# A change to a kernel

A Trainium2 kernel in raw Bass. Each change is traced through the code before it is run; then its result is given, and at the end why.

## The inputs

From the reference program:

~~~python
kernel_name = 'mk_sandwich_d2_jaxref_r8_92eb59'
~~~

The reference program's inputs, by name, type and shape:

~~~text
L0_attn_resid: float32 [4, 512, 128]
L0_attn_W_Q: float32 [32, 128, 32]
L0_attn_W_K: float32 [32, 128, 32]
L0_attn_W_V: float32 [256, 128, 1]
L0_attn_W_O: float32 [256, 1, 128]
L0_attn_b_Q: float32 [32, 32]
L0_attn_b_K: float32 [32, 32]
L0_attn_b_V: float32 [256, 1]
L0_attn_virtual_k: float32 [16, 32, 32]
L0_attn_virtual_v: float32 [16, 256, 1]
L0_ffn_wqkv: float32 [2, 128, 1536]
L0_ffn_q_scale: float32 [2, 64]
L0_ffn_k_scale: float32 [2, 64]
L0_ffn_wo: float32 [2, 512, 128]
L0_ffn_ln_g: float32 [2, 128]
L0_ffn_ln_b: float32 [2, 128]
L0_ffn_w1: float32 [2, 128, 682]
L0_ffn_b1: float32 [2, 682]
L0_ffn_w2: float32 [2, 341, 128]
L0_ffn_b2: float32 [2, 128]
L1_attn_gamma: float32 [128]
L1_attn_beta: float32 [128]
L1_attn_Wq: float32 [128, 128]
L1_attn_Wk: float32 [128, 128]
L1_attn_Wv: float32 [128, 128]
L1_attn_Wr: float32 [128, 128]
L1_attn_u_bias: float32 [16, 8]
L1_attn_v_bias: float32 [16, 8]
L1_attn_Wo: float32 [128, 128]
L1_attn_bo: float32 [128]
L1_attn_rel_pos_emb: float32 [1251, 128]
L1_ffn_w_gate: int32 [384, 128]
L1_ffn_w_up: int32 [384, 128]
L1_ffn_w_down: int32 [128, 384]
~~~

## The kernel

This version passes the check below. Parts that the changes do not touch are left out, as marked.

~~~python
from contextlib import ExitStack
import numpy as np
import concourse.bass as bass
from concourse import mybir
ALU = mybir.AluOpType
ACT = mybir.ActivationFunctionType
AX = mybir.AxisListType
F32 = mybir.dt.float32
F32R = mybir.dt.float32r
BF16 = mybir.dt.bfloat16
I32 = mybir.dt.int32
P = 128
B, N, D = 4, 512, 128
# ... lines 14 to 17 left out
AH, AD, AR, AV = 32, 32, 8, 16
GH = P // AD
AG = AH // GH
KN = N + AV
PITCH = N + AV
NB = 2
# ... lines 24 to 34 left out
class Store:
# ... lines 36 to 41 left out
    def sems(self, *names):
        return [self.sem(n) for n in names]
def clear(nc, sems):
    nums = sorted(s.num for s in sems)
    starts = [n for n in nums if n - 1 not in nums]
    ends = [n + 1 for n in nums if n + 1 not in nums]
    for first, end in zip(starts, ends):
        nc.all_engine_barrier(sems_to_clear=range(first, end))
def causal_attention(nc, X, zd, sd, ps, c, d):
    with ExitStack() as ctx:
# ... lines 52 to 60 left out
        with ExitStack() as ctx0:
# ... lines 62 to 66 left out
            st = s0.sb("st", [P, TT, 6])
            mv = s0.sb("mv", [P, TT, 2])
            rstd = s0.sb("rstd", [P, TT])
            names = (x_in, w_in, m_in, stats, stats_done, pow_done, xn_done, xt_done, xt_used, zeroed, vv_in, x0_done,
                     v_ready, v_done) = s0.sems(
                *"x_in w_in m_in stats stats_done pow_done xn_done xt_done xt_used zeroed vv_in x0_done v_ready v_done".split())
            with nc.Block() as block:
                @block.sync
# ... lines 75 to 84 left out
                @block.gpsimd
# ... lines 86 to 89 left out
                @block.vector
                def _(v):
                    v.wait_ge(x_in, 16)
                    for t in range(TT):
                        nc.vector.bn_stats(st[:, t, :], X[:, t, :]).then_inc(stats, 1)
                    v.wait_ge(stats, TT)
                    for t in range(TT):
                        nc.vector.bn_aggr(mv[:, t, :], st[:, t, :]).then_inc(stats, 1)
                    v.wait_ge(stats, 2 * TT)
                    nc.vector.tensor_scalar(mv[:, :, 1], mv[:, :, 1], EPS, None, ALU.add).then_inc(stats_done, 1)
                    v.wait_ge(pow_done, 1)
                    for t in range(TT):
                        if t >= 2:
                            v.wait_ge(xt_done, t - 1)
                        nc.vector.tensor_scalar(xn[:, t % 2, :], X[:, t, :], mv[:, t, 0:1], rstd[:, t:t + 1],
                                                ALU.subtract, ALU.mult).then_inc(xn_done, 1)
                    v.wait_ge(w_in, 32)
                    for n in range(TT + B):
                        v.wait_ge(v_ready, n + 1)
                        if n < TT:
                            r = P - AV if n % NT == NT - 1 else P
                            nc.vector.tensor_tensor(V[0:r, n // NT, n % NT, :], ps[0:r, 4 + n % 2, 0:AH * AR], bv[0:r],
                                                    ALU.add).then_inc(v_done, 1)
                        else:
                            for h in range(GH):
                                r = slice(32 * h, 32 * h + 32)
                                cols = slice(AR * h, AR * h + AR)
                                nc.vector.tensor_tensor(
                                    V0[r, n - TT], ps[r, 4 + n % 2, 0:AH * AR].rearrange("p (g c) -> p g c", g=AG)[:, :, cols],
                                    bv[r].rearrange("p (g c) -> p g c", g=AG)[:, :, cols], ALU.add).then_inc(v_done, 1)
                @block.tensor
                def _(pe):
                    for t in range(TT):
                        pe.wait_ge(xn_done, t + 1)
                        if t >= 4:
                            pe.wait_ge(xt_used, t - 3)
                        nc.tensor.transpose(ps[:, t % 4, 0:P], xn[:, t % 2, :], c["ident"][:]).then_inc(xt_done, 1)
                    pe.wait_ge(w_in, 32)
                    pe.wait_ge(xt_used, TT)
                    pe.wait_ge(x0_done, B)
                    for n in range(TT + B):
                        if n >= 2:
                            pe.wait_ge(v_done, n - 1 if n - 2 < TT else TT + GH * (n - 1 - TT))
                        if n < TT:
                            r = P - AV if n % NT == NT - 1 else P
                            nc.tensor.matmul(ps[0:r, 4 + n % 2, 0:AH * AR], xnT[:, P * n + AV:P * n + AV + r], wv[:],
                                             start=True, stop=True).then_inc(v_ready, 1)
                        else:
                            lhs = x0[:, n - TT].rearrange("p h k -> p (h k)")
                            nc.tensor.matmul(ps[:, 4 + n % 2, 0:AH * AR], lhs, wv[:],
                                             start=True, stop=True).then_inc(v_ready, 1)
                @block.scalar
                def _(act):
                    act.wait_ge(zeroed, 1)
                    for t in range(TT):
                        act.wait_ge(xt_done, t + 1)
                        if t % NT == 0:
                            first = ps[:, t % 4, 0:AV].rearrange("p (o k) -> p o k", o=1).to_broadcast([P, GH, AV])
                            nc.scalar.copy(x0[:, t // NT, :, 0:AV], first).then_inc(x0_done, 1)
                        nc.scalar.copy(xnT[:, P * t:P * t + P], ps[:, t % 4, 0:P]).then_inc(xt_used, 1)
            clear(nc, names)
        attention_groups(nc, s, zd, sd, ps, c, d, xnT, V, V0, own, W, bias, vk, mask)
def attention_groups(nc, s, zd, sd, ps, c, d, xnT, V, V0, own, W, bias, vk, mask):
    STEPS = AG * B // NB
    U = NB * GH
    UNITS = STEPS * U
    SLOTS = 2 * GH
    SW = 32
    SCALE = AD ** -0.5
    Qst = [s.sb(f"Qst{i}", [P, GH, NB, N], F32R) for i in range(2)]
    Kst = [s.sb(f"Kst{i}", [P, GH, NB, KN], F32R) for i in range(2)]
    qh = s.sb("qh", [P, NB, N], F32R)
    ql = s.sb("ql", [P, NB, N], F32R)
    kh = s.sb("kh", [P, NB, KN], F32R)
    kl = s.sb("kl", [P, NB, KN], F32R)
    rot = s.sb("rot", [P, 4, N])
    Pm = s.sb("Pm", [P, 2, NT, PITCH])
    PT = s.sb("PT", [P, SLOTS, 10, P])
    P0 = s.sb("P0", [P, 2, NT, GH * 32])
    P0T = s.sb("P0T", [P, N])
    Vm = s.sb("Vm", [P, 2, NT, GH * SW])
    V0m = s.sb("V0m", [P, 2, GH * SW])
    zs = s.sb("zs", [P, 2, N])
# ... lines 173 to 182 stand in the diff
    PJ, O, SA, SC, TB = 0, 1, 2, 4, 5
    S_of = {3: 0, 2: 528, 1: 1024, 0: 1296}
    S = ps[:, SA:SC + 1, :].rearrange("p a n -> p (a n)")
    width = lambda qt: P * (qt + 1) + AV
    TBANK = [[(qt, 0) for qt in range(NT)], [(qt, 1) for qt in range(1, NT)], [(2, 2), (3, 2), (3, 3)]]
    KEYS = ((0, 4), (4, 7), (7, 9), (9, 10))
    PARTS = ((0, (1, 0)), (1, (3, 2)))
    buf = lambda st: st // 2 % 2
    filled = lambda st: STK * (st // 2 + 1)
    loaded = lambda st: 48 * (st // 4 + 1)
    with nc.Block() as block:
        @block.sync
        def _(sp):
            def weights(g):
                if g >= 2:
                    sp.wait_ge(stt_done, 8 * (2 * g - 2))
                    sp.wait_ge(lo_done, 4 * (2 * g - 2))
                k = g % 2
# ... lines 201 to 219 stand in the diff
                for h in range(GH):
                    r = GH * AR * g + AR * h
                    sp.dma_start(zd[b, r:r + AR, :], zs[SW * h:SW * h + AR, bb % 2, :]).then_inc(z_out[bb % 2], 16)
                    sp.dma_start(sd[b, GH * g + h:GH * g + h + 1, :], zs[SW * h + AR:SW * h + AR + 1, bb % 2, :])\
                        .then_inc(z_out[bb % 2], 16)
            weights(0)
# ... lines 226 to 238 stand in the diff
                store(bb)
            for k in range(2):
                sp.wait_ge(z_out[k], 16 * 2 * GH * STEPS)
        @block.gpsimd
        def _(pool):
            def add_pair(st, m):
                k = 4 * st + m
                pool.wait_ge(stt_done, 2 * k + 2)
                half = rot[:, 2 * (m % 2), :]
                nc.gpsimd.tensor_tensor(half, half, rot[:, 2 * (m % 2) + 1, :], ALU.add).then_inc(added, 1)
            def split_lo(st, m):
                k = 4 * st + m
# ... lines 251 to 257 stand in the diff
                    ins = nc.gpsimd.tensor_tensor(kl[:, m // 2, N:KN], vk[:, buf(st), :], kh[:, m // 2, N:KN].bitcast(F32),
                                                  ALU.subtract)
                ins.then_inc(lo_done, 1)
            def first_keys(u):
                bb, h = u // GH, u % GH
                pool.wait_ge(exp_done, 4 * u + 4)
                if h == 0 and bb >= 2:
                    pool.wait_ge(p0_tr, bb - 1)
                nc.gpsimd.tensor_copy(P0[:, bb % 2, :, 32 * h:32 * h + AV], Pm[:, u % 2, :, 0:AV]).then_inc(p0_done, 1)
            for j, pad in enumerate((P0, Vm, V0m)):
                nc.gpsimd.memset(pad[:], 0.0).then_inc(pad_done, 1)
                pool.wait_ge(pad_done, j + 1)
            for m in range(4):
                add_pair(0, m)
                split_lo(0, m)
            for k in range(UNITS):
                st = k // U + 1
                if k % 2 == 1 and st < STEPS:
                    add_pair(st, k % U // 2)
                first_keys(k)
                if k % 2 == 1 and st < STEPS:
                    split_lo(st, k % U // 2)
        @block.tensor
        def _(pe):
            def project(st, n):
                k = 8 * st + n
                b = NB * (st % 2) + n // 4
                if k >= 1:
                    pe.wait_ge(stt_done, k)
                if st % 2 == 0 and n == 0:
                    pe.wait_ge(w_in[buf(st)], loaded(st))
                nc.tensor.matmul(ps[:, PJ, :], W[:, buf(st), n % 4, :], xnT[:, b * N:(b + 1) * N], start=True, stop=True)\
                    .then_inc(pj_ready, 1)
            def scores(u, part):
                st = u // U
                q, k = Qst[st % 2], Kst[st % 2]
                i, h = u % U // GH, u % GH
                if h == 0 and part == 0:
                    pe.wait_ge(stk[st % 2][i], filled(st))
                if u >= 1:
                    pe.wait_ge(nm_ready, 4 * (u - 1) + 2 + 2 * part)
                todo = (((1, ((0, 272),)), (0, ((0, 144),))), ((3, ((0, 512), (512, 16))), (2, ((0, 400),))))[part]
                for qt, pieces in todo:
                    for at, w in pieces:
                        lo = S_of[qt] + at
                        ins = nc.tensor.matmul(S[:, lo:lo + w], q[:, h, i, P * qt:P * qt + P], k[:, h, i, at:at + w],
                                               start=True, stop=True)
                ins.then_inc(s_ready, 1)
            def transposes(u, k):
                if k == 1:
# ... lines 308 to 326 stand in the diff
                    pe.wait_ge(vm_done, 2 * bb + 2)
                    pe.wait_ge(eva, 2 * GH * (bb + 1))
                    pe.wait_ge(evd, GH * (bb + 1))
                    if bb >= 1:
                        pe.wait_ge(z_ev, bb)
                for kt in kts:
                    a, z = KEYS[kt]
                    for h in range(GH):
                        ins = nc.tensor.matmul(ps[SW * h:SW * h + SW, O, P * kt:N], Vm[:, bb % 2, kt, SW * h:SW * h + SW],
                                               PT[:, (GH * bb + h) % SLOTS, a:z, :].rearrange("p j n -> p (j n)"),
                                               start=kt == 0, stop=False, skip_group_check=True)
                ins.then_inc(pv_done, 1)
            def first_values(bb):
                pe.wait_ge(p0_ev, bb + 1)
                nc.tensor.matmul(ps[:, O, :], V0m[:, bb % 2, :], P0T[:], start=False, stop=True, skip_group_check=True)\
                    .then_inc(z_ready, 1)
            for n in range(8):
                project(0, n)
            pe.wait_ge(ones_done, 4)
            for k in range(UNITS + 4):
                if k < UNITS:
                    scores(k, 0)
                if k >= 6 and k % GH == 2:
                    first_transposes((k - 6) // GH)
                if k < UNITS:
                    if k // U + 1 < STEPS:
                        project(k // U + 1, k % U)
                    scores(k, 1)
                if 1 <= k <= UNITS:
                    for part in (1, 2, 0):
                        transposes(k - 1, part)
                bb = (k - 5) // GH
                if k >= 5 and (k - 5) % GH < 3 and bb < UNITS // GH:
                    values(bb, ((0,), (1,), (2, 3))[(k - 5) % GH])
                    if (k - 5) % GH == 2:
                        first_values(bb)
        @block.vector
        def _(v):
            def rotate_half(st, n):
                k = 8 * st + n
                v.wait_ge(pj_ready, k + 1)
                if k >= 4:
                    v.wait_ge(lo_done, (k - 4) // 2 + 1)
                nc.vector.scalar_tensor_tensor(rot[:, n % 4, :], ps[:, PJ, :], bias[:, buf(st), n % 4:n % 4 + 1], tab[:, n % 2, :],
                                               ALU.add, ALU.mult).then_inc(stt_done, 1)
            def maxima(u, part):
                if part == 0 and u >= 2:
                    v.wait_ge(t_done, 3 * (u - 1))
                    v.wait_ge(p0_done, u - 1)
                v.wait_ge(s_ready, 2 * u + part + 1)
                for qt in PARTS[part][1]:
                    w = width(qt)
                    nc.vector.tensor_tensor_reduce(
                        out=Pm[:, u % 2, qt, 0:w], in0=S[:, S_of[qt]:S_of[qt] + w], in1=mask[:, N + AV - w:N + AV],
                        scale=-SCALE, scalar=-BIG, op0=ALU.add, op1=ALU.min, accum_out=nm[:, u % 2, qt:qt + 1]).then_inc(nm_ready, 1)
            def evacuate(u):
                v.wait_ge(t_done, 3 * u + 1)
                if u >= SLOTS:
                    v.wait_ge(pv_done, 3 * (u // GH - 2) + 2)
                nc.vector.tensor_copy(PT[:, u % SLOTS, 4:7, :].rearrange("p j n -> p (j n)"), ps[:, TB + 1, 0:3 * P])\
                    .then_inc(evd, 1)
            def first_evacuate(bb):
# ... lines 389 to 395 stand in the diff
                    v.wait_ge(z_ready, bb - 1)
                nc.vector.tensor_copy(
                    Vm[:, bb % 2].rearrange("p t (h x) -> p t h x", h=GH)[:, :, :, 0:AR],
                    V[:, b, :, g * GH * AR:(g + 1) * GH * AR].rearrange("p t (h r) -> p t h r", h=GH)).then_inc(vm_done, 1)
                nc.vector.tensor_tensor(V0m[:, bb % 2, :].rearrange("p (h x) -> p h x", h=GH)[:, :, 0:AR],
                                        V0[:, b, g, :].rearrange("p (o r) -> p o r", o=1).to_broadcast([P, GH, AR]),
                                        own[:].rearrange("p (h o) -> p h o", o=1).to_broadcast([P, GH, AR]),
                                        ALU.mult).then_inc(vm_done, 1)
            def outputs(bb):
                v.wait_ge(z_ready, bb + 1)
                if bb >= 2:
                    v.wait_ge(z_out[bb % 2], 16 * 2 * GH * (bb // 2))
                nc.vector.tensor_copy(zs[:, bb % 2, :], ps[:, O, :]).then_inc(z_ev, 1)
            v.wait_ge(tab_in, 16)
            v.wait_ge(w_in[0], 48)
            for n in range(8):
                rotate_half(0, n)
            v.wait_ge(pad_done, 3)
            for k in range(2):
                nc.vector.memset(Vm[:, k].rearrange("p t (h x) -> p t h x", h=GH)[:, :, :, AR:AR + 1], 1.0).then_inc(ones_done, 1)
                nc.vector.tensor_copy(V0m[:, k].rearrange("p (h x) -> p h x", h=GH)[:, :, AR], own[:]).then_inc(ones_done, 1)
            for k in range(UNITS + 5):
                if k < UNITS:
                    maxima(k, 0)
                if k >= 6 and k % GH == 2:
                    first_evacuate((k - 6) // GH)
                if k < UNITS:
                    if k // U + 1 < STEPS:
                        rotate_half(k // U + 1, k % U)
                    maxima(k, 1)
                    if k % GH == 2:
                        group_values(k // GH)
                if 1 <= k <= UNITS:
                    evacuate(k - 1)
                if k >= 8 and k % GH == 0:
                    outputs(k // GH - 2)
        @block.scalar
        def _(act):
            def split_hi(st, m):
# ... lines 435 to 441 stand in the diff
                        act.wait_ge(w_in[buf(st)], loaded(st))
                    nc.scalar.copy(kh[:, m // 2, N:KN], vk[:, buf(st), :])
                nc.scalar.copy(hi[:, m // 2, 0:N], rot[:, 2 * (m % 2), :]).then_inc(hi_done, 1)
            def exps(u):
                for part, tiles in PARTS:
                    act.wait_ge(nm_ready, 4 * u + 2 * part + 2)
                    for qt in tiles:
                        row = Pm[:, u % 2, qt, 0:width(qt)]
                        nc.scalar.activation(row, row, ACT.Exp, scale=-1.0, bias=nm[:, u % 2, qt:qt + 1]).then_inc(exp_done, 1)
            def evacuate(u):
                for order, (k, a, z) in enumerate(((2, 7, 10), (0, 0, 4))):
                    act.wait_ge(t_done, 3 * u + 2 + order)
                    if u >= SLOTS:
# ... lines 455 to 462 stand in the diff
                if k >= 1:
# ... lines 464 to 470 stand in the diff
    ang = (np.arange(N, dtype=np.float32)[:, None] / freq[None, :]).astype(np.float32)
    sign = np.where(np.arange(AD) < AD // 2, -1.0, 1.0)
    cos, sin = np.cos(ang).T, np.sin(ang).T * sign[:, None]
    t = np.stack([cos, sin], axis=1)
    return np.tile(t, (GH, 1, 1)).astype(np.float32)
def by_group(w):
    w = w.reshape(AG, GH, w.shape[1], w.shape[2]).transpose(0, 2, 1, 3)
    return w.reshape(AG, w.shape[1], -1)
def swap(w):
    return np.roll(w, w.shape[-1] // 2, axis=-1)
def arrays_of(i):
    a = {"x": i["L0_attn_resid"]}
    wq, wk, bq, bk = i["L0_attn_W_Q"], i["L0_attn_W_K"], i["L0_attn_b_Q"], i["L0_attn_b_K"]
    a["a_w"] = np.stack([by_group(w) for w in (wq, swap(wq), wk, swap(wk))], axis=2)
    a["a_b"] = np.stack([by_group(b[:, None, :])[:, 0] for b in (bq, swap(bq), bk, swap(bk))], axis=2)
    a["a_vk"] = by_group(i["L0_attn_virtual_k"].transpose(1, 0, 2)).reshape(AG, AV, P).transpose(0, 2, 1)
    a["a_vv"] = i["L0_attn_virtual_v"].reshape(AV, AH * AR)
    a["a_wv"] = i["L0_attn_W_V"].reshape(AH * AR, D).T
    a["a_bv"] = np.broadcast_to(i["L0_attn_b_V"].reshape(1, AH * AR), (P, AH * AR))
    a["a_wo"] = i["L0_attn_W_O"].reshape(2, P, D).transpose(1, 0, 2)
    a["a_sel"] = np.tile(np.repeat(np.eye(AH, dtype=np.float32), AR, axis=1).reshape(AH, 2, P), (B, 1, 1))
    a["a_tab"] = rope_tables()
    a["a_own"] = np.repeat(np.eye(GH, dtype=np.float32), AD, axis=0)
    a["ident"] = np.eye(P, dtype=np.float32)
    kk = np.arange(P)
    a["a_mask"] = np.concatenate([np.zeros((P, N + AV - P)), np.where(kk[None, :] > kk[:, None], BIG, 0.0)], axis=1).astype(np.float32)
    return a
class Norm:
    def __init__(self, s, name):
        self.st = s.sb(name + "_st", [P, NT, 6])
        self.mv = s.sb(name + "_mv", [P, NT, 2])
        self.rstd = s.sb(name + "_rstd", [P, NT])
        self.out = s.sb(name + "_out", [P, NT, D])
    def variance(self, nc, link, x, eps):
        for t in range(NT):
            link.add(nc.vector.bn_stats(self.st[:, t, :], x[:, t, :]))
        link.wait()
        for t in range(NT):
            link.add(nc.vector.bn_aggr(self.mv[:, t, :], self.st[:, t, :]))
        link.wait()
        return nc.vector.tensor_scalar(self.mv[:, :, 1], self.mv[:, :, 1], eps, None, ALU.add)
    def power(self, nc, c):
        return nc.gpsimd.tensor_tensor(self.rstd[:], self.mv[:, :, 1], c["mhalf"][:, 0:NT], ALU.pow)
    def apply(self, nc, link, out, x):
        for t in range(NT):
            link.add(nc.vector.tensor_scalar(out[:, t, :], x[:, t, :], self.mv[:, t, 0:1], self.rstd[:, t:t + 1],
                                             ALU.subtract, ALU.mult))
        link.wait()
FL, FH, FD = 2, 8, 64
FI = FH * FD
FW = 64
HID = int(D * 4 * 2 / 3)
HP = FH // 2
HC = 3
HW = HC * P
ONE = P - 32
FE = FD + 1
def local_layers(nc, X, zd, sd, ps, c, d, rw):
    with ExitStack() as ctx:
        s = Store(nc, ctx, "f")
        t = {
            "wqkv": s.sb("wqkv", [P, FL, 3 * FI]), "wo": s.sb("wo", [P, FL, 4, D]), "w1": s.sb("w1", [P, FL, 2, HW]),
            "w2": s.sb("w2", [P, FL, HC, D]), "b1": s.sb("b1", [P, FL, 2, HC]), "lgb": s.sb("lgb", [P, FL, 2]),
            "tab": s.sb("tab", [P, FL, 2, 2, NT, FD]), "band": s.sb("band", [P, 2, P]),
            "xb": s.sb("xb", [P, TT, D]), "hT": s.sb("hT", [P, B, N + 1]), "kT": s.sb("kT", [P, HP, B, FW + N]),
            "Vb": s.sb("Vb", [P, 4, FH, FE]), "Vs": s.sb("Vs", [P, 8, FH, FE]), "HT": s.sb("HT", [P, 2, HC, 2 * P]),
            "none": s.sb("none", [1, FW]),
        }
        with ExitStack() as ctx0:
            outputs_and_inputs(nc, Store(nc, ctx0, "o"), X, zd, sd, ps, c, d, t, rw)
        local_items(nc, s, X, ps, c, t)
def outputs_and_inputs(nc, s, X, zd, sd, ps, c, d, t, rw):
    wo = s.sb("wo", [P, 2, D])
    sel = s.sb("sel", [P, 2, P])
    z = s.sb("z", [P, B, 2, N])
    sums = s.sb("sums", [P, N])
    base = s.sb("base", [P, 2, 2, NT, FD])
    sc = s.sb("sc", [P, FL, 2, 2, FD])
    yn = s.sb("yn", [P, 2, NT, D])
    st = s.sb("st", [P, 2, B, NT, 6])
# ... lines 551 to 553 left out
    names = (s_in, w_in, sc_in, fw_in, rw_in, filled, tabbed, r_done, r_ready, z_done, y_ready, y_var, y_pow, y_shift, yn_done, x_done,
             f_var, f_pow, f_shift, xb_done, link_) = s.sems(
        *("s_in w_in sc_in fw_in rw_in filled tabbed r_done r_ready z_done y_ready y_var y_pow y_shift yn_done x_done "
          "f_var f_pow f_shift xb_done link").split())
    z_in = s.sems(*(f"z_in{b}" for b in range(B)))
    Y = 4
    with nc.Block() as block:
        @block.sync
        def _(sp):
# ... lines 563 to 568 left out
            for dst, src in ((base, "f_base"), (sc, "f_sc")):
                sp.dma_start(dst[:], d[src]).then_inc(sc_in, 16)
            for name in ("wqkv", "wo", "w1", "w2", "b1", "lgb", "band"):
                sp.dma_start(t[name][:], d["f_" + name]).then_inc(fw_in, 16)
            for dst, src in rw.tensors():
                sp.dma_start(dst[:], d["r_" + src]).then_inc(rw_in, 16)
            sp.wait_ge(fw_in, 7 * 16)
            sp.wait_ge(rw_in, 8 * 16)
        @block.tensor
# ... lines 578 to 602 left out
        @block.gpsimd
# ... lines 604 to 640 left out
        @block.scalar
# ... lines 642 to 660 left out
        @block.vector
# ... lines 662 to 720 left out
    clear(nc, [*names, *z_in])
# ... lines 722 to 726 left out
def local_items(nc, s, X, ps, c, tt):
# ... lines 728 to 742 left out
    on = s.sb("on", [P, 2, FI])
    oT = s.sb("oT", [P, 2, 4, P])
    hs = s.sb("hs", [P, 8, D])
    st = s.sb("st", [P, 4, 6])
# ... lines 747 to 755 left out
    names = (x_tr, hT_ev, qk_ready, v_ready, sq_done, v_ev, rope_done, add_done, sq_used, ss_done, rr_done, kmul_done,
             qkT_ready, qT_ev, kT_ev, s_ready, sm_done, exp_done, pt_ready, pt_ev, pv_done, on_done, oT_ready, oT_ev,
             y_ready, resid_done, var_done, pow_done, hn_done, hn_tr, hn_ev, up_ready, gelu_done, h_done, y2_ready, r2_done,
             fin_var, fin_pow, fin_done, link_) = s.sems(
        *("x_tr hT_ev qk_ready v_ready sq_done v_ev rope_done add_done sq_used ss_done rr_done kmul_done "
          "qkT_ready qT_ev kT_ev s_ready sm_done exp_done pt_ready pt_ev pv_done on_done oT_ready oT_ev "
          "y_ready resid_done var_done pow_done hn_done hn_tr hn_ev up_ready gelu_done h_done y2_ready r2_done "
          "fin_var fin_pow fin_done link").split())
    vs_in = s.sems("vs0", "vs1", "vs2", "vs3")
    hs_in = s.sems("hs0", "hs1", "hs2", "hs3")
# ... lines 766 to 777 left out
    with nc.Block() as block:
        @block.sync
# ... lines 780 to 805 left out
        @block.tensor
        def _(pe):
            def turn_x(i):
# ... lines 809 to 816 left out
                nc.tensor.transpose(ps[:, V, 0:P], xb[:, i.x, :], c["ident"][:]).then_inc(x_tr, 1)
            def project(i):
# ... lines 819 to 822 left out
                for j, bank in enumerate((Q, K, V)):
# ... lines 824 to 828 left out
            def turn_qk(i):
# ... lines 830 to 833 left out
                for j in range(2 * HP):
                    ins = nc.tensor.transpose(ps[:, S0 + j // HP, P * (j % HP):P * (j % HP) + P], R1[:, n % 2, P * j:P * j + P],
                                              c["ident"][:])
                ins.then_inc(qkT_ready, 1)
            def scores(i):
# ... lines 839 to 848 left out
                ins.then_inc(s_ready, 1)
            def turn_p(i, half):
# ... lines 851 to 856 left out
                for j in range(HP):
                    ins = nc.tensor.transpose(ps[:, T, P * j:P * j + P], Sm[:, n % 2, HP * half + j, :], c["ident"][:])
# ... lines 859 to 877 left out
            def turn_out(i):
                n = i.n
                pe.wait_ge(on_done, n + 1)
                for j in range(4):
                    ins = nc.tensor.transpose(ps[:, T, P * j:P * j + P], on[:, n % 2, P * j:P * j + P], c["ident"][:])
# ... lines 883 to 889 left out
            def turn_h(p, n):
                pe.wait_ge(hn_done, 2 * p + 2)
                pe.wait_ge(v_ev, min(n + 1, ITEMS))
                for j in range(2):
                    ins = nc.tensor.transpose(ps[:, V, P * j:P * j + P], hn[:, (2 * p + j) % 4, :], c["ident"][:])
# ... lines 895 to 952 left out
        @block.scalar
# ... lines 954 to 1033 left out
        @block.gpsimd
# ... lines 1035 to 1063 left out
        @block.vector
        def _(v):
# ... lines 1066 to 1096 left out
            def mask(i):
                n = i.n
                v.wait_ge(s_ready, n + 1)
# ... lines 1100 to 1194 left out
    clear(nc, [*names, *vs_in, *hs_in])
def xpos_tables():
# ... lines 1197 to 1207 left out
    a = np.stack([np.stack([cos * scale, cos / scale]), np.stack([sin * scale, sin / scale])])
    return a.reshape(2, 2, NT, P, FD).transpose(3, 0, 1, 2, 4).astype(np.float32)
def band_masks():
# ... lines 1211 to 1213 left out
    return np.stack([np.where(m, 0.0, -BIG) for m in (first, ok)], axis=1).astype(np.float32)
# ... lines 1215 to 1220 left out
def arrays_of_layers(i):
# ... lines 1222 to 1224 left out
    return {
# ... lines 1226 to 1230 left out
        "f_lgb": np.stack([i["L0_ffn_ln_g"], i["L0_ffn_ln_b"]], axis=-1).transpose(1, 0, 2),
        "f_sc": rows(np.stack([np.stack([qs, ks], 1), np.stack([swap(qs), swap(ks)], 1)], 1)),
# ... lines 1233 to 1260 left out
def relative_heads(nc, s, X, ps, c, d, rw, out):
    QUAD = RG * NT
    QUADS = B * RG
    STEPS = QUAD * QUADS
    PAIRS = STEPS // 2
# ... lines 1266 to 1303 left out
    names = (qv_done, qu_done, bd_ready, bd_ev, ac_ready, sx_done, exp_done, t_ready, t_ev, pv_done, rs_done, on_done, zeroed,
             vm_done, rs_tr, rs_ev, rs_ready, o_ev, y_ready, y_done, x_done, link_, var_, pow_,
             wgu_in, wd_in, w_done, gvar, gpow, gn_done, g_tr, gT_done, up_ready, g_done, h_done, hT_ready, hT_ev, gy_ready, ovar, opow,
     gx_done, stored,
     emb_ready, emb_ev, xvar, xpow, xn_done, x_tr, xT_done, q_ready, qu_ev, qv_ev, k_ready, k_ev, v_ready, v_ev) = s.sems(
        *("qv_done qu_done bd_ready bd_ev ac_ready sx_done exp_done t_ready t_ev pv_done rs_done on_done zeroed "
          "vm_done rs_tr rs_ev rs_ready o_ev y_ready y_done x_done link var pow "
          "wgu_in wd_in w_done gvar gpow gn_done g_tr gT_done up_ready g_done h_done hT_ready hT_ev gy_ready ovar opow "
          "gx_done stored "
          "emb_ready emb_ev xvar xpow xn_done x_tr xT_done q_ready qu_ev qv_ev k_ready k_ev v_ready v_ev").split())
    wr = s.sems(*(f"wr{k}" for k in range(BUFS)))
    rd = s.sems(*(f"rd{k}" for k in range(SCRATCH)))
    BDB, AC, TB, O = (0, 1, 7), 2, 4, 6
# ... lines 1317 to 1320 left out
    has = lambda n: 0 <= n < STEPS
# ... lines 1322 to 1327 left out
    with nc.Block() as block:
        @block.sync
# ... lines 1330 to 1356 left out
        @block.gpsimd
# ... lines 1358 to 1374 left out
        @block.tensor
        def _(pe):
# ... lines 1377 to 1380 left out
            def turn_x(b):
# ... lines 1382 to 1384 left out
                for t in range(NT):
                    ins = nc.tensor.transpose(ps[:, XB[b], P * t:P * t + P], xn[:, b, t, :], c["ident"][:])
# ... lines 1387 to 1426 left out
            def turn(n):
# ... lines 1428 to 1430 left out
                for j in range(NT):
                    ins = nc.tensor.transpose(ps[:, TB + n % 2, P * j:P * j + P], Sx[:, n // 2 % SCRATCH, n % 2, P * j:P * j + P],
                                              c["ident"][:])
                ins.then_inc(t_ready, 1)
            def values(quad, kt, half):
                b, r = quad // RG, quad % RG
                cols = slice(N // 2 * half, N // 2 * half + N // 2)
                if kt == 0 and half == 0:
                    pe.wait_ge(t_ev, QUAD * (quad + 1))
                    pe.wait_ge(vm_done, RG * (b + 1))
# ... lines 1441 to 1448 left out
            def finish(b, part):
                if part == 0:
                    pe.wait_ge(rs_done, b + 1)
                    pe.wait_ge(o_ev, b + 1)
                    for t in range(NT):
                        ins = nc.tensor.transpose(ps[0:RH, O, P * t:P * t + P], rs[:, t, :], c["ident"][:])
# ... lines 1455 to 1463 left out
            def turn_in(b):
# ... lines 1465 to 1467 left out
                for t in range(NT):
                    ins = nc.tensor.transpose(ps[:, XG[b], P * t:P * t + P], xn[:, b % (B - 1), t, :], c["ident"][:])
                ins.then_inc(g_tr, 1)
            def up(n):
                b, t = n // NT, n % NT
                if n == 0:
                    pe.wait_ge(w_done, 2)
                    pe.wait_ge(sx_done, STEPS)
# ... lines 1476 to 1484 left out
            def turn_h(n):
# ... lines 1486 to 1488 left out
                for k in range(GC):
                    ins = nc.tensor.transpose(ps[:, HTB, P * k:P * k + P], H[:, n % 2, P * k:P * k + P], c["ident"][:])
                ins.then_inc(hT_ready, 1)
            def down(n):
                b, t = n // NT, n % NT
                pe.wait_ge(hT_ev, n + 1)
                if n == 0:
                    pe.wait_ge(t_ev, STEPS)
# ... lines 1497 to 1511 left out
            for m in range(END):
# ... lines 1513 to 1526 left out
                if 0 <= quad < QUADS:
                    for piece, at_place in enumerate(spread(quad)):
# ... lines 1529 to 1544 left out
        @block.scalar
        def _(act):
# ... lines 1547 to 1560 left out
            def own_values(b, r):
# ... lines 1562 to 1567 left out
                nc.scalar.copy(Vm[:, b % 2, :, :, 40 * r:40 * r + RD],
                               V[:, b].rearrange("p t (g e) -> p t g e", g=RG)[:, :, :, RD * r:RD * r + RD]).then_inc(vm_done, 1)
# ... lines 1570 to 1630 left out
        @block.vector
        def _(v):
# ... lines 1633 to 1649 left out
            def mask(dst, src, quad, done, free, per):
# ... lines 1651 to 1655 left out
                nc.vector.tensor_scalar(dst[:, quad % 2, :], src[:, quad // RG, :], hm[:, quad % RG:quad % RG + 1], None,
# ... lines 1657 to 1666 left out
            def evacuate(n):
# ... lines 1668 to 1672 left out
                nc.vector.tensor_copy(PT[:, quad % 2, g, :, P * lt:P * lt + P],
                                      ps[:, TB + n % 2, :].rearrange("p (j n) -> p j n", j=NT)).then_inc(t_ev, 1)
# ... lines 1675 to 1779 left out
    clear(nc, [*names, *wr, *rd])
def arrays_of_rest(i):
    emb = i["L1_attn_rel_pos_emb"][MAX_LEN - (N - 1):MAX_LEN - (N - 1) + RW]
    p = np.arange(P)
    return {
        "r_w": np.stack([i["L1_attn_Wq"], i["L1_attn_Wk"], i["L1_attn_Wv"], i["L1_attn_Wr"]], axis=1),
        "r_gb": np.stack([i["L1_attn_gamma"], i["L1_attn_beta"]], axis=1),
        "r_uv": np.stack([i["L1_attn_u_bias"].reshape(P), i["L1_attn_v_bias"].reshape(P)], axis=1),
# ... lines 1788 to 1792 left out
        "g_wgu": np.stack([i["L1_ffn_w_gate"].T, i["L1_ffn_w_up"].T], axis=1),
        "g_wd": i["L1_ffn_w_down"].T.reshape(GC, P, D).transpose(1, 0, 2),
    }
def program(nc, d, out):
    with ExitStack() as ctx:
        s = Store(nc, ctx, "m")
        X = s.sb("X", [P, TT, D])
        c = {"ident": s.sb("ident", [P, P]), "mhalf": s.sb("mhalf", [P, 16])}
        ps = ctx.enter_context(nc.psum_tensor("ps", [P, 8, 512], F32))
        names = c_in, c_done = s.sems("c_in", "c_done")
        with nc.Block() as block:
            @block.sync
            def _(sp):
                sp.dma_start(c["ident"][:], d["ident"]).then_inc(c_in, 16)
                sp.wait_ge(c_in, 16)
            @block.vector
# ... lines 1809 to 1811 left out
        clear(nc, names)
# ... lines 1813 to 1830 left out
~~~

## The check

Each version is built for the chip and then run in the instruction-level simulator with its race detector on. The run must end, and the outputs must be finite and agree with the reference within bounds. A version can fail by a data race, a semaphore race, a deadlock, NaN or inf, wrong values, a read of memory that it has not written, or a refusal by the build. The simulator fills memory that was never written with NaN and refuses most reads of bytes that still belong to an earlier tile.

## Change 1, to the kernel above

~~~diff
--- before.py
+++ after.py
@@ -173,10 +173,11 @@
     tab = s.sb("tab", [P, 2, N])
     nm = s.sb("nm", [P, 2, NT])
     names = (w0, w1, pj_ready, stt_done, added, hi_done, lo_done, s_ready, nm_ready, exp_done, t_done, evd, eva, pv_done,
-             tab_in, pad_done, ones_done, p0_done, p0_tr, p0_ev, vm_done, z_ready, z_ev, z0, z1, bounced) = s.sems(
+             tab_in, pad_done, ones_done, p0_done, p0_tr, p0_ev, vm_done, z_ready, z_ev, z0, z1) = s.sems(
         *("w0 w1 pj_ready stt_done added hi_done lo_done s_ready nm_ready exp_done t_done evd eva pv_done "
-          "tab_in pad_done ones_done p0_done p0_tr p0_ev vm_done z_ready z_ev z0 z1 bounced").split())
+          "tab_in pad_done ones_done p0_done p0_tr p0_ev vm_done z_ready z_ev z0 z1").split())
     w_in, z_out = (w0, w1), (z0, z1)
+    bounced = s.sems(*(f"bounced{m}" for m in range(4)))
     bounce = [[nc.dram_tensor(f"bounce{k}{m}", (2, P, KN), F32, kind="Internal").ap() for m in range(4)] for k in range(2)]
     stk = [s.sems(f"stk{k}0", f"stk{k}1") for k in range(2)]
     STK = 16 * 2 * 4
@@ -201,19 +202,13 @@
                 sp.dma_start(W[:, k], d["a_w"][g]).then_inc(w_in[k], 16)
                 sp.dma_start(bias[:, k], d["a_b"][g]).then_inc(w_in[k], 16)
                 sp.dma_start(vk[:, k], d["a_vk"][g]).then_inc(w_in[k], 16)
-            def stack(st, m):
+            def to_memory(st, m):
                 i, k = m // 2, 4 * st + m
                 width_ = (N, KN)[m % 2]
-                dst, halves = ((Qst, (qh, ql)), (Kst, (kh, kl)))[m % 2]
+                halves = ((qh, ql), (kh, kl))[m % 2]
                 for j, (src, made) in enumerate(zip(halves, (hi_done, lo_done))):
                     sp.wait_ge(made, k + 1)
-                    sp.dma_start(bounce[st % 2][m][j, :, 0:width_], src[:, i].bitcast(F32)).then_inc(bounced, 16)
-                sp.wait_ge(bounced, 32 * (k + 1))
-                if st >= 2:
-                    sp.wait_ge(s_ready, 2 * (U * (st - 2) + GH * (i + 1)))
-                for block, j in enumerate(((0, 1, 0, 1), (0, 0, 1, 1))[m % 2]):
-                    sp.dma_start(dst[st % 2][32 * block:32 * block + 32, :, i].bitcast(F32),
-                                 bounce[st % 2][m][j, :, 0:width_].rearrange("(h c) n -> c h n", h=GH)).then_inc(stk[st % 2][i], 16)
+                    sp.dma_start(bounce[st % 2][m][j, :, 0:width_], src[:, i].bitcast(F32)).then_inc(bounced[m], 16)
             def store(bb):
                 g, b = bb // B, bb % B
                 sp.wait_ge(z_ev, bb + 1)
@@ -226,13 +221,13 @@
             sp.dma_start(tab[:], d["a_tab"]).then_inc(tab_in, 16)
             weights(1)
             for m in range(4):
-                stack(0, m)
+                to_memory(0, m)
             for st in range(STEPS):
                 if st % 2 == 1 and st // 2 + 2 < AG:
                     weights(st // 2 + 2)
                 for m in range(4):
                     if st + 1 < STEPS:
-                        stack(st + 1, m)
+                        to_memory(st + 1, m)
                     if m % 2 == 0 and 2 * st + m // 2 >= 2:
                         store(2 * st + m // 2 - 2)
             for bb in range(2 * STEPS - 2, 2 * STEPS):
@@ -251,7 +246,7 @@
                 pool.wait_ge(hi_done, k + 1)
                 hi, lo = ((qh, ql), (kh, kl))[m % 2]
                 if k >= 4:
-                    pool.wait_ge(bounced, 32 * (k - 3))
+                    pool.wait_ge(bounced[m], 32 * st)
                 ins = nc.gpsimd.tensor_tensor(lo[:, m // 2, 0:N], rot[:, 2 * (m % 2), :], hi[:, m // 2, 0:N].bitcast(F32),
                                               ALU.subtract)
                 if m % 2:
@@ -308,19 +303,19 @@
                     pe.wait_ge(exp_done, 4 * u + 4)
                     if u >= 1:
                         pe.wait_ge(evd, u)
+                    if u >= GH and u % GH == 1:
+                        pe.wait_ge(p0_ev, u // GH)
                 elif u >= 1:
                     pe.wait_ge(eva, 2 * u - (1 if k == 2 else 0))
-                if k == 0 and u >= GH and u % GH == 1:
-                    pe.wait_ge(p0_ev, u // GH)
                 for j, (qt, kt) in enumerate(TBANK[k]):
                     at = AV + P * kt
                     ins = nc.tensor.transpose(ps[:, TB + k, P * j:P * j + P], Pm[:, u % 2, qt, at:at + P], c["ident"][:])
                 ins.then_inc(t_done, 1)
             def first_transposes(bb):
                 pe.wait_ge(p0_done, GH * (bb + 1))
-                pe.wait_ge(eva, 2 * min(GH * (bb + 1) + 1, UNITS))
+                pe.wait_ge(evd, min(GH * (bb + 1) + 1, UNITS))
                 for qt in range(NT):
-                    ins = nc.tensor.transpose(ps[:, TB, P * qt:P * qt + P], P0[:, bb % 2, qt, :], c["ident"][:])
+                    ins = nc.tensor.transpose(ps[:, TB + 1, P * qt:P * qt + P], P0[:, bb % 2, qt, :], c["ident"][:])
                 ins.then_inc(p0_tr, 1)
             def values(bb, kts):
                 if kts[0] == 0:
@@ -389,7 +384,7 @@
                 v.wait_ge(p0_tr, bb + 1)
                 if bb >= 1:
                     v.wait_ge(z_ready, bb)
-                nc.vector.tensor_copy(P0T[:], ps[:, TB, :]).then_inc(p0_ev, 1)
+                nc.vector.tensor_copy(P0T[:], ps[:, TB + 1, :]).then_inc(p0_ev, 1)
             def group_values(bb):
                 g, b = bb // B, bb % B
                 if bb >= 2:
@@ -435,7 +430,7 @@
                 k = 4 * st + m
                 act.wait_ge(added, k + 1)
                 if k >= 4:
-                    act.wait_ge(bounced, 32 * (k - 3))
+                    act.wait_ge(bounced[m], 32 * st)
                 hi = (qh, kh)[m % 2]
                 if m % 2:
                     if st % 2 == 0:
@@ -455,8 +450,20 @@
                         act.wait_ge(pv_done, 3 * (u // GH - 2) + 3)
                     nc.scalar.copy(PT[:, u % SLOTS, a:z, :].rearrange("p j n -> p (j n)"), ps[:, TB + k, 0:P * (z - a)])\
                         .then_inc(eva, 1)
+            def stack(st, m):
+                i, k = m // 2, 4 * st + m
+                width_ = (N, KN)[m % 2]
+                dst = (Qst, Kst)[m % 2]
+                act.wait_ge(bounced[m], 32 * (st + 1))
+                if st >= 2:
+                    act.wait_ge(s_ready, 2 * (U * (st - 2) + GH * (i + 1)))
+                for block, j in enumerate(((0, 1, 0, 1), (0, 0, 1, 1))[m % 2]):
+                    act.dma_start(dst[st % 2][32 * block:32 * block + 32, :, i].bitcast(F32),
+                                  bounce[st % 2][m][j, :, 0:width_].rearrange("(h c) n -> c h n", h=GH)).then_inc(stk[st % 2][i], 16)
             for m in range(4):
                 split_hi(0, m)
+            for m in range(4):
+                stack(0, m)
             for k in range(UNITS + 1):
                 if k < UNITS:
                     exps(k)
@@ -464,7 +471,9 @@
                     evacuate(k - 1)
                 if k % 2 == 1 and k < UNITS and k // U + 1 < STEPS:
                     split_hi(k // U + 1, k % U // 2)
-    clear(nc, [*names, *stk[0], *stk[1]])
+                if k % 2 == 0 and k >= 4 and (k - 4) // U + 1 < STEPS:
+                    stack((k - 4) // U + 1, (k - 4) % U // 2)
+    clear(nc, [*names, *bounced, *stk[0], *stk[1]])
 def rope_tables():
     freq = (np.float32(10000.0) ** (np.arange(AD // 2, dtype=np.float32) / np.float32(AD / 2))).astype(np.float32)
     freq = np.concatenate([freq, freq])
~~~

### Trace

**Step 1, the diff in order.**
- `bounced` leaves `names` and becomes four semaphores, one per `m`.
- `stack` on sync becomes `to_memory`: only the two DMAs into `bounce[st % 2][m]`, adding 16 each to `bounced[m]`. The `bounced` and `s_ready` waits leave that queue.
- Both sync loops call `to_memory`.
- Pool `split_lo` waits `bounced[m] >= 32 * st`.
- `transposes`: the `p0_ev` wait moves from part 0 (bank 5) to part 1 (bank 6).
- `first_transposes` writes bank TB+1 = 6 and waits on `evd` instead of `eva`; `first_evacuate` reads bank 6.
- `split_hi` waits `bounced[m] >= 32 * st`.
- The scalar engine gets `stack`, which issues DMAs from `bounce` to `Qst`/`Kst`: four prologue calls, then one at even k >= 4.
- `clear` includes `*bounced`.

Constants: GH=4, AG=8, STEPS=16, U=8, UNITS=128, SLOTS=8.

**Step 2, hi/lo buffer reuse.** `hi[:, m // 2]` with `((qh, ql), (kh, kl))[m % 2]` gives each m its own slice: m=0 qh[0], 1 kh[0], 2 qh[1], 3 kh[1]. Each (st, m) adds 32 to `bounced[m]`, so before step st the full total is 32·st. `split_hi(1,0)` waits for 32, `split_hi(15,3)` for 480. That means both the hi and lo DMAs of st-1 have landed. The lo DMA followed `lo_done`, so Pool's read of hi is over too. `ql`/`kl` get the same count in `split_lo`. Reuse is ordered.

**Step 3, can partial increments meet a wait?** The Trainium skill's DMA page warns that two DMAs in flight on one semaphore can fill each other's count. Here hi and lo share `bounced[m]`, but no wait uses the middle value 32·st+16; every wait is for a full pair. Could step st+1's hi DMA fill in for st's lo? That DMA needs `hi_done >= 4(st+1)+m+1`, and `split_hi(st+1, m)` first waits `bounced[m] >= 32 * (st+1)`. So the next pair starts only after the previous total is complete. Pool's wait comes after its `hi_done` wait, so its total was already reached by the right increments.

**Step 4, order of `stack` on the scalar engine.** `split_hi(st,m)` runs at k=8(st-1)+2m+1, `stack(st,m)` at k=8(st-1)+2m+4. First: k=4 gives (1,0). Middle: k=12 gives (2,0), k=14 gives (2,1). Last: k=122 gives (15,3), since 118//8+1=15 and 118%8//2=3; k=124 gives 16 and is refused. All 60 loop pairs occur, plus four in the prologue. `split_hi(st+1,m)` at 8st+2m+1 comes after `stack(st,m)` at 8st+2m-4.

**Step 5, DRAM bounce.** Read after write: `act.wait_ge(bounced[m], 32 * (st + 1))` covers both DMAs. Write after read: reads now start from another queue. Can `to_memory(2,m)` overwrite `bounce[0][m]` while `stack(0,m)` reads? It needs `hi_done` for step 2, hence `added`, hence `rotate_half(2,n)`, which vector issues at k=8+n after `maxima(k,0)` waits `s_ready >= 2k+1`. PE signals that after `scores(0,0)` and `scores(4,0)` waited `stk[0][0]` and `stk[0][1]` for 128, which is eight DMAs times 16. So the reads had completed. The chain shifts by eight units for later steps.

**Step 6, Qst/Kst.** `stack(2,0)` waits `s_ready >= 2*(0+4)=8`, and m=2 waits 16; the units reading that half are done. `filled(st)` = 128·(st//2+1) counts only full sets, and step st+2 increments only after PE has passed step st's wait. The destination expression is [32, 4, width] against source "c h n" [32, 4, width]: legal, with no cast and no transpose, and the Trainium skill's DMA page lists plain DMAs from ACT as HWDGE. The names used (`Qst`, `stk`, `s_ready`) are in the enclosing scope.

**Step 7, can the in-order scalar queue deadlock?** At k=8st+4+2m it waits for `to_memory(st+1,m)`. That needs Pool's `split_lo` at k=8st+2m+1, after `first_keys` of that unit; its `exp_done` came from `exps` three iterations earlier. Prologue: all four `split_hi(0,m)` precede `stack(0,0)`, and Pool's and sync's work for step 0 needs nothing later from scalar.

Sync may be held by a store. `to_memory(st+1,1)` follows `store(2st-2)`, needing `outputs` at vector k=8st, while scalar needs the copy at k=8st+6. `store(2st-1)` needs vector k=8st+4, and `stack(st+1,3)` is at 8st+10. `weights(st//2+2)` needs `stt_done >= 8(st+1)` and `lo_done >= 4(st+1)`, all from the preceding step.

PE needs `stk[..][0]` at u=8st+8, from stacks at k=8st+4 and 8st+6; `stk[..][1]` at u=8st+12, from k=8st+8 and 8st+10. Before those stacks scalar runs `exps` up to 8st+10, whose scores need no second-half fill. No cycle.

**Step 8, bank 6.** `first_transposes(0)` at PE k=6 follows `transposes(4,1)`, and `evd >= 5` means `evacuate(4)` has read it. Next on that bank, `transposes(5,1)` waits `p0_ev >= 1`. Middle: bb=1 at k=10 waits evd 9, after `transposes(8,1)`; u=9 then waits `p0_ev >= 2`. Last: bb=31 at k=130 waits min(129,128)=128, and u=125 already waited `p0_ev >= 31`. No transposes follow. The other users of bank 6 wait `evd >= u`.

Four transposes fill 512 columns and `first_evacuate` reads 512. Bank 5 loses a user; its part 0 still waits `eva >= 2u`, covering both scalar copies.

**Step 9, deadlock on the new pair of waits?** Vector at k=6 runs `first_evacuate(0)` after `maxima(6,0)`; it needs `p0_tr >= 1`, which needs `evacuate(4)`, issued in vector's k=5, and `p0_done >= 4` from Pool's k=3. `evacuate(5)` comes after `first_evacuate(0)`, matching PE's order. P0T reuse keeps its `z_ready >= bb` wait, whose `first_values(bb-1)` is at PE k=4bb+3, before 4bb+6.

**Step 10, ending.** The last `bounced[m]` value, 512, is waited by `stack(15,m)`; PE waits all `stk` totals. No increment is left in flight at `clear`, which names the new semaphores. Three more semaphores is small next to the later lists.

**Step 11, forecast.** No place was left with a fault. The riskiest new access is the scalar-queue read of `bounce`, which shares no queue with its writer; `act.wait_ge(bounced[m], 32 * (st + 1))` closes it, and the `stk` wait in `scores` closes the reverse direction. The version should run to its end with the same values.

Verdict before the run: it passes the check (chance of passing: 93 in 100).

### Result

The version passed the check. It also gave the right result on a Trainium2 chip.

## Why change 1 passed

A near version failed with a semaphore race:

~~~text
SemaphoreRace: Activation (I-7596) waits for semaphore $141 a_bounced >= 32, which can be met by SP (I-389) (incremented it to 16), SP (I-391) (incremented it to 32) and also by SP (I-397) (incremented it to 80), SP (I-399) (incremented it to 96): on hardware the wait may pass after either.
~~~

From that version to this one (the hunks that bear on the fault; 2 others are left out):

~~~diff
--- before.py
+++ after.py
@@ -174,8 +174,9 @@
     nm = s.sb("nm", [P, 2, NT])
     names = (w0, w1, pj_ready, stt_done, added, hi_done, lo_done, s_ready, nm_ready, exp_done, t_done, evd, eva, pv_done,
-             tab_in, pad_done, ones_done, p0_done, p0_tr, p0_ev, vm_done, z_ready, z_ev, z0, z1, bounced) = s.sems(
+             tab_in, pad_done, ones_done, p0_done, p0_tr, p0_ev, vm_done, z_ready, z_ev, z0, z1) = s.sems(
         *("w0 w1 pj_ready stt_done added hi_done lo_done s_ready nm_ready exp_done t_done evd eva pv_done "
-          "tab_in pad_done ones_done p0_done p0_tr p0_ev vm_done z_ready z_ev z0 z1 bounced").split())
+          "tab_in pad_done ones_done p0_done p0_tr p0_ev vm_done z_ready z_ev z0 z1").split())
     w_in, z_out = (w0, w1), (z0, z1)
+    bounced = s.sems(*(f"bounced{m}" for m in range(4)))
     bounce = [[nc.dram_tensor(f"bounce{k}{m}", (2, P, KN), F32, kind="Internal").ap() for m in range(4)] for k in range(2)]
     stk = [s.sems(f"stk{k}0", f"stk{k}1") for k in range(2)]
@@ -208,5 +209,5 @@
                 for j, (src, made) in enumerate(zip(halves, (hi_done, lo_done))):
                     sp.wait_ge(made, k + 1)
-                    sp.dma_start(bounce[st % 2][m][j, :, 0:width_], src[:, i].bitcast(F32)).then_inc(bounced, 16)
+                    sp.dma_start(bounce[st % 2][m][j, :, 0:width_], src[:, i].bitcast(F32)).then_inc(bounced[m], 16)
             def store(bb):
                 g, b = bb // B, bb % B
@@ -430,5 +431,5 @@
                 act.wait_ge(added, k + 1)
                 if k >= 4:
-                    act.wait_ge(bounced, 32 * (k - 3))
+                    act.wait_ge(bounced[m], 32 * st)
                 hi = (qh, kh)[m % 2]
                 if m % 2:
@@ -454,5 +455,5 @@
                 width_ = (N, KN)[m % 2]
                 dst = (Qst, Kst)[m % 2]
-                act.wait_ge(bounced, 32 * (k + 1))
+                act.wait_ge(bounced[m], 32 * (st + 1))
                 if st >= 2:
                     act.wait_ge(s_ready, 2 * (U * (st - 2) + GH * (i + 1)))
~~~

The weakest place is the first wait in the moved `stack`. It now runs on the scalar engine, so sync no longer waits after each pair and `to_memory(0, m)` can have several pairs of DMAs in flight. The lines that keep it right are `.then_inc(bounced[m], 16)` and `act.wait_ge(bounced[m], 32 * (st + 1))`.

In the near version all pairs add to one `bounced`. By 16s, m=0 brings it to 32, m=1 to 64 and m=2 to 96. The message names increments to 16 and 32, likely the m=0 pair, and to 80 and 96, likely the m=2 pair. Either can meet `>= 32`, likely `stack(0, 0)`. Why the m=1 pair is not named is not shown. The original kernel held sync at `sp.wait_ge(bounced, 32 * (k + 1))` before the next pair.

With one semaphore per m, the next pair on `bounced[m]` belongs to step st+1. Its first DMA needs `hi_done` from `split_hi(st + 1, m)`, which first waits `bounced[m]` for 32·(st+1), the full previous total.

The deciding rule comes from the message: a wait must not be reachable by an increment that it did not count and that is ordered neither after the wait nor after the increments it counted. The DMA page of the Trainium skill warns of the same: DMAs in flight on one semaphore can fill each other's count.

The trace in hindsight. The forecast was right. Step 3 decided it: it asked whether a later DMA could fill the count and closed the question with `split_hi` holding back the next pair until 32·(st+1) is reached. The recounts agree: 480 for `split_hi(15,3)`, 128 for `filled(0)`, 60 loop pairs, 512 at the end, and `evd` 5, 9 and 128 for bank 6. No step rested on a wait in left-out lines. The simulator run met no race and no deadlock, in agreement with steps 5 to 9, and the chip run gave the right result. The trace did not set the four semaphores against a single shared one, though its argument in step 3 is the one needed.

To carry over. When a wait that kept DMA pairs apart moves from the issuing queue to another engine, check which later DMAs can now add to the same semaphore before the wait passes. A shared count is sound only where the next pair cannot add to it until the waited total is reached, or where only the joint total of the pairs in flight is waited for.
